# A change to a kernel

A Trainium2 kernel in raw Bass. Each change is traced through the code before it is run; then its result is given, and at the end why.

## The inputs

From the reference program:

~~~python
kernel_name = 'mk_macaron_d1_jaxref_r8_3975e0'
_drawn_inputs = setup_inputs
def setup_inputs(seed: int=0):
    np.random.seed(seed)
    _w = jnp.asarray
    def _L0_attn_setup():
        import jax, jax.numpy as jnp
        import numpy as np
        HEADS = 16
        KV_HEADS = 4
        DIM_HEAD = 128
        DIM = 256
        ROPE_BASE = 10000.0
        def rotate_half(t):
            t1, t2 = jnp.split(t, 2, axis=-1)
            return jnp.concatenate((-t2, t1), axis=-1)
        def apply_rotary(t, cos, sin):
            return t * cos + rotate_half(t) * sin
        key = jax.random.key(seed)
        ks = jax.random.split(key, 6)
        b, n = (4, 128)
        s = 1.0 / np.sqrt(DIM)
        x = jax.random.normal(ks[0], (b, n, DIM), dtype=jnp.float32)
        Wq = jax.random.normal(ks[1], (DIM, HEADS * DIM_HEAD), dtype=jnp.float32) * s
        Wk = jax.random.normal(ks[2], (DIM, KV_HEADS * DIM_HEAD), dtype=jnp.float32) * s
        Wv = jax.random.normal(ks[3], (DIM, KV_HEADS * DIM_HEAD), dtype=jnp.float32) * s
        Wo = jax.random.normal(ks[4], (HEADS * DIM_HEAD, DIM), dtype=jnp.float32) * s
        head_scale = 1.0 + 0.02 * jax.random.normal(ks[5], (1, HEADS, 1, 1), dtype=jnp.float32)
        return {'x': x, 'Wq': Wq, 'Wk': Wk, 'Wv': Wv, 'Wo': Wo, 'head_scale': head_scale}
    _L0_attn_in = _L0_attn_setup()
    def _L0_ffn_setup():
        import jax, jax.numpy as jnp
        import numpy as np
        D_MODEL = 256
        D_EXPERT = 1024
        EPS = 1e-08
        def ternary_quant(w):
            scale = jnp.mean(jnp.abs(w)) + EPS
            q = jnp.clip(jnp.round(w / scale), -1.0, 1.0) * scale
            return w + jax.lax.stop_gradient(q - w)
        key = jax.random.key(seed)
        k_x, k_up, k_gate, k_down = jax.random.split(key, 4)
        std_in = 1.0 / np.sqrt(D_MODEL)
        std_exp = 1.0 / np.sqrt(D_EXPERT)
        return {'x': jax.random.normal(k_x, (4, 256, D_MODEL), dtype=jnp.float32), 'W_up': jax.random.normal(k_up, (D_EXPERT, D_MODEL), dtype=jnp.float32) * std_in, 'W_gate': jax.random.normal(k_gate, (D_EXPERT, D_MODEL), dtype=jnp.float32) * std_in, 'W_down': jax.random.normal(k_down, (D_MODEL, D_EXPERT), dtype=jnp.float32) * std_exp}
    _L0_ffn_in = _L0_ffn_setup()
    _d = {'L0_attn_x': _L0_attn_in['x'], 'L0_attn_Wq': _L0_attn_in['Wq'], 'L0_attn_Wk': _L0_attn_in['Wk'], 'L0_attn_Wv': _L0_attn_in['Wv'], 'L0_attn_Wo': _L0_attn_in['Wo'], 'L0_attn_head_scale': _L0_attn_in['head_scale'], 'L0_ffn_W_up': _L0_ffn_in['W_up'], 'L0_ffn_W_gate': _L0_ffn_in['W_gate'], 'L0_ffn_W_down': _L0_ffn_in['W_down']}
    _x0 = _d['L0_attn_x']
    _d['L0_attn_x'] = jax.random.normal(jax.random.fold_in(jax.random.key(seed), 1), (16, 256, 256), dtype=_x0.dtype)
    del _x0
    return _d
def setup_inputs(seed=0):
    import zlib
    import numpy as np
    out = dict(_drawn_inputs(seed))
    spreads = {}
    factors = {}
    for name, (base, spread) in spreads.items():
        noise = np.random.default_rng([zlib.crc32(name.encode()), seed]).standard_normal(out[name].shape)
        drawn = base * np.exp(spread * noise) if base else spread * noise
        out[name] = jnp.asarray(drawn.astype(out[name].dtype))
    for name, factor in factors.items():
        out[name] = (out[name] * factor).astype(out[name].dtype)
    return out
~~~

## The kernel

This version passes the check below. Parts that the changes do not touch are left out, as marked.

~~~python
from contextlib import ExitStack
import numpy as np
import concourse.bass as bass
from concourse import mybir
F32 = mybir.dt.float32
F16 = mybir.dt.float16
ALU = mybir.AluOpType
ACT = mybir.ActivationFunctionType
AX = mybir.AxisListType
BATCH, SEQ, D = 16, 256, 256
HEADS, KV, DH = 16, 4, 128
E = 1024
TOK = BATCH * SEQ
P = 128
DC = D // P
FC = E // P
TILE = 512
TILES = TOK // TILE
SUB = TILE // P
# ... lines 20 to 30 left out
def program(nc, x, wq, wk, wv, wo, hscale, wu, wg, wd, cos_t, sin_t, out):
    ctx = ExitStack()
    with ctx:
        def sb(name, shape, dt):
            return ctx.enter_context(nc.sbuf_tensor(name, shape, dt))
        def pb(name):
            return ctx.enter_context(nc.psum_tensor(name, [P, 512], F32))
        def sem(name):
            return ctx.enter_context(nc.semaphore(name))
        X = sb("X", [P, TOK // P * D], F32)
# ... lines 41 to 51 left out
        ARENA = sb("ARENA", [P, 8192], F32)
        RQ, RO = ARENA[:, 0:4096], ARENA[:, 4096:8192]
        OH = ARENA[:, 0:2048].bitcast(F16)
        OL = ARENA[:, 2048:4096].bitcast(F16)
        XN7 = ARENA[:, 4096:5120].rearrange("p (t c s d) -> p t c s d", t=2, c=DC, s=2)
# ... lines 57 to 59 left out
        SCR = sb("SCR", [P, 9216], F32)
        RU, RG, RD = X[:, 4096:6144], X[:, 6144:8192], SCR[:, 4096:6144]
        RK, RV = SCR[:, 7168:8192], SCR[:, 8192:9216]
# ... lines 63 to 65 left out
        SG, H32 = pieces(0, 1024, F32, 2), pieces(1024, 2048, F32, 2)
        HH, HL = pieces(2048, 3072, F16, 4), pieces(3072, 4096, F16, 4)
        XN = SCR[:, 6144:7168].rearrange("p (t c s d) -> p t c s d", t=2, c=DC, s=2)
        M1, M2 = pieces(0, 1024, F32, 2), pieces(1024, 2048, F32, 2)
        QF, KF = pieces(3072, 4096, F32, 2), pieces(4096, 5120, F32, 2)
        VH, VL = (ARENA[:, lo:lo + 512].bitcast(F16).rearrange("p (g n) -> p g n", g=2) for lo in (6656, 7168))
        EX = SCR[:, 5632:7168].rearrange("p (b n) -> p b n", b=2)
        PR = ARENA[:, 5120:6656].bitcast(F16).rearrange("p (b n) -> p b n", b=2)
        PT = SCR[:, 7168:8704].bitcast(F16).rearrange("p (b k n) -> p b k n", b=2, k=12)
        XN2 = SCR[:, 8704:9216].rearrange("p (c s d) -> p c s d", c=DC, s=2)
        COS = sb("COS", [P, 256], F32)
        SIN = sb("SIN", [P, 256], F32)
        ST = sb("ST", [P, 4, 6], F32)
# ... lines 79 to 84 stand in the diff
        PSUMS = sb("PSUMS", [P, 4], F32)
        FSC = sb("FSC", [P, 4], F32)
        FHALF = sb("FHALF", [P, 4], F32)
        FNEG = sb("FNEG", [P, 4], F32)
# ... lines 89 to 93 left out
        PMAX = sb("PMAX", [P, 16], F32)
        PM4 = sb("PM4", [P, P], F32)
# ... lines 96 to 99 left out
        AFAC = sb("AFAC", [P, 4], F32)
# ... lines 101 to 105 left out
        RS = sb("RS", [P, 2, 4], F32)
# ... lines 107 to 112 left out
        xin = [sem(f"x_in{i}") for i in range(4)]
        ffn_raw = [sem(f"ffn_raw{i}") for i in range(3)]
        attn_raw, hs_in, tab_in = sem("attn_raw"), sem("hs_in"), sem("tab_in")
        consts = sem("consts_ready")
        neghalf = sem("neghalf_ready")
        ones = sem("ones_ready")
        f_part = [sem(f"f_partial{i}") for i in range(3)]
        tern = [sem(f"ternary_ready{i}") for i in range(3)]
        f_tot, f_sc, less = (sem(n) for n in ("f_total", "f_scales", "tern_cmp"))
        a_sc_dve = sem("a_scale_steps")
# ... lines 123 to 130 stand in the diff
                                            "down_done", "y_done", "x_done")} for l in range(2)]
        half_done, out_done = sem("last_sums_half_done"), sem("out_done")
        proj, swap, mul, add, v_hi, v_lo = (
            sem(n) for n in ("proj_done", "rope_swapped", "rope_mul", "rope_add", "v_hi", "v_lo"))
        s_done, mx, ex, rcp, pn = (
            sem(n) for n in ("scores_done", "max_done", "exp_done", "recip_done", "probs_normed"))
        pt_t = [sem(f"probs_turned{i}") for i in range(2)]
        p_hi, p_lo, o_done, oh, ol = (
            sem(n) for n in ("probs_hi", "probs_lo", "o_done", "o_hi", "o_lo"))
        w_done, x2, a_st, a_mv, a_ve, a_rs, a_xn, a_hi, a_lo, a_x = (
            sem("at_" + n) for n in ("wo_done", "x2", "stats", "meanvar", "vareps", "rstd", "xn", "hi", "lo", "turned"))
        xv = x.rearrange("b (t p) d -> p (b t) d", p=P)
        ov = out.rearrange("b (t p) d -> p (b t) d", p=P)
        XV = X[:, :].rearrange("p (j d) -> p j d", d=D)
        def wait(eng, s, value):
            if not isinstance(value, int) or value > 0:
                eng.wait_ge(s, value)
        def wait_alone(eng, s, value):
            if not isinstance(value, int):
                value = eng.to_reg(value)
                eng.wait_ge(consts, 5)
            eng.wait_ge(s, value)
        BLOCKS = ((0, 128), (128, 384))
        flat = lambda a: a[:, :, :].rearrange("p c n -> p (c n)")
# ... lines 155 to 163 stand in the diff
                cut = lambda a: a[:, :, q * 256:(q + 1) * 256]
                return cut(raw.rearrange("p (c e) -> p c e", c=DC)), cut(t)
# ... lines 166 to 181 stand in the diff
            return XXB[:, bass.ds(2 * n, 2), part * 512 + c * SEQ:part * 512 + (c + 1) * SEQ]
        def x_rows(b, part, c, lo=0, size=SEQ):
            return XX[:, bass.ds(b * 1024 + (part * 512 + c * SEQ + lo), size)]
        def batches(eng, body):
            body(0)
            body(1)
            with eng.Fori(2, BATCH) as b:
                body(b)
            body(BATCH)
        def for_tiles(eng, body):
            body(0)
            with eng.Fori(1, TILES) as n:
                body(n)
        block = ctx.enter_context(nc.Block())
        @block.sync
        def _(sp):
# ... lines 198 to 203 left out
            sp.dma_start(RK, wk.rearrange("(c p) e -> p c e", p=P)).then_inc(attn_raw, 16)
            sp.dma_start(RV, wv.rearrange("(c p) e -> p c e", p=P)).then_inc(attn_raw, 16)
            sp.dma_start(RQ, wq.rearrange("(c p) e -> p c e", p=P)).then_inc(attn_raw, 16)
            sp.dma_start(RO, wo.rearrange("(h p) d -> p h d", p=P)).then_inc(attn_raw, 16)
            def turn_norm(q, tile, turned):
                if isinstance(q, int):
                    sp.wait_ge(ln_lo, q)
                else:
                    ready = sp.to_reg(q)
                    sp.wait_ge(consts, 5)
                    sp.wait_ge(ln_lo, ready)
                sp.dma_start_transpose(XX[:, bass.ds(tile * 2048, 2048)].rearrange("p (k n) -> p k n", n=P),
                                       NHL[:, :, :, :].rearrange("p t m n -> p (t m n)")).then_inc(ln_x[turned], 16)
# ... lines 217 to 235 left out
            def batch(b):
                for i in range(PAIRS):
                    if real(b, i, 3):
                        e, par = PAIRS * b + i - 3, (i - 3) % 2
                        if isinstance(e, int):
                            sp.wait_ge(p_lo, e + 1)
                            wait(sp, o_done, e - 1)
# ... lines 243 to 254 left out
            with sp.Fori(0, TILES - 1) as n:
                sp.wait_ge(ff[1]["x_done"], n * SUB + SUB)
                sp.dma_start(ov[:, bass.ds(n * SUB, SUB), :], XV[:, bass.ds(n * SUB, SUB), :]).then_inc(out_done, 16)
            for half in range(2):
                j = TOK // P - SUB + 2 * half
                sp.wait_ge(ff[1]["x_done"], j + 2)
# ... lines 261 to 263 left out
        def _(gp):
            gp.memset(NEGHALF[:, :], -0.5).then_inc(neghalf, 1)
            gp.memset(PMAX[:, :], 0.0).then_inc(consts, 1)
            gp.memset(IDF[:, :], 0.0).then_inc(consts, 1)
            gp.memset(MASK[:, :], 0.0).then_inc(consts, 1)
            gp.wait_ge(consts, 3)
            gp.affine_select(out=IDF[:, :], in_=IDF[:, :], compare_op=ALU.not_equal, fill=1.0, base=0,
                             pattern=[[-1, P]], channel_multiplier=1).then_inc(consts, 1)
            gp.affine_select(out=MASK[:, P:2 * P], in_=MASK[:, P:2 * P], compare_op=ALU.is_ge, fill=MASKED, base=0,
                             pattern=[[-1, P]], channel_multiplier=1).then_inc(consts, 1)
            gp.memset(ONES[:, :], 1.0).then_inc(ones, 1)
            gp.memset(PM4[:, :], 0.0).then_inc(ones, 1)
            def rstd(q):
                wait(gp, ln_xn, 4 * q)
                wait_alone(gp, ln_mv, 4 * q + 4)
# ... lines 279 to 291 stand in the diff
            def rope_add(r, m, dst, scored):
                wait(gp, s_done, scored)
                gp.wait_ge(mul, r + 1)
                gp.tensor_tensor(dst, M1[:, m, :], M2[:, m, :], ALU.add).then_inc(add, 1)
            def rows_rstd(e):
                wait_alone(gp, a_mv, 2 * e + 2)
                gp.tensor_scalar(VE[:, 0:2], MV[:, 0:2, 1], 1.0 / LNS ** 2, EPS / LNS ** 2, ALU.mult, ALU.add).then_inc(a_ve, 1)
                gp.wait_ge(a_ve, e + 1)
                gp.tensor_tensor(RSTD[:, 0:2], VE[:, 0:2], NEGHALF[:, 0:2], ALU.pow).then_inc(a_rs, 1)
            def norm(e, par):
                wait_alone(gp, rcp, e + 1)
                for hh in range(2):
                    for blk, (lo, hi) in enumerate(BLOCKS):
                        c, lo, hi = 2 * hh + blk, 384 * hh + lo, 384 * hh + hi
                        last = gp.tensor_scalar(EX[:, par, lo:hi], EX[:, par, lo:hi], RI[:, par, c:c + 1], PS, ALU.mult, ALU.mult)
                last.then_inc(pn, 1)
            def batch(b):
                for i in range(PAIRS):
# ... lines 310 to 312 left out
                    if real(b, i, 0):
                        if k == 0:
                            if isinstance(b, int) and b + i == 0:
                                gp.wait_ge(ff[0]["down_done"], FC * TILES - 2)
                            rope_add(r - 1, 1 - m, KF[:, g, :], 8 * u - 8)
                        if isinstance(b, int) and b + i == 0:
                            gp.wait_ge(ff[0]["down_done"], FC * TILES)
# ... lines 320 to 322 left out
                    if i == 0 and ends(b) is not None:
                        rows_rstd(ends(b))
                    if isinstance(b, int) and (b, i) == (0, 1):
                        rstd(2 * TILES - 1)
# ... lines 327 to 339 stand in the diff
            act.dma_start(COS[:, :], cos_t).then_inc(tab_in, 16)
            act.dma_start(SIN[:, :], sin_t).then_inc(tab_in, 16)
            def first_hi():
# ... lines 343 to 384 stand in the diff
                act.copy(NHL2[:, 0, :], XN2.rearrange("p c s d -> p (c s d)")).then_inc(a_hi, 1)
            act.wait_ge(neghalf, 1)
            act.activation(WARM[:, 0:1], NEGHALF[:, 0:1], ACT.Silu)
            act.wait_ge(ffn_raw[0], 16)
            act.activation(flat(TU), RU, ACT.Abs, accum_out=PSUMS[:, 0:1]).then_inc(f_part[0], 1)
            first_hi()
# ... lines 391 to 401 stand in the diff
                    last = act.copy(M2[d:d + 64, m, :], PJ[m][s:s + 64, :])
                last.then_inc(swap, 1)
            def batch(b):
                for i in range(PAIRS):
                    g, k = divmod(i, 4)
                    u, t = 2 * b + g, PAIRS * b + i
                    if real(b, i, 0):
                        r, m = 5 * u + 1 + k, (5 * g + 1 + k) % 2
                        if k == 0:
                            act.wait_ge(proj, 6 * u + 1)
                            if isinstance(b, int) and b + i == 0:
                                act.wait_ge(ff[0]["hl_done"], FC * TILES - 1)
                            rope_swap(r - 1, 1 - m)
                        act.wait_ge(proj, 6 * u + 2 + k)
                        if isinstance(b, int) and b + i == 0:
                            act.wait_ge(ff[0]["hl_done"], FC * TILES)
# ... lines 418 to 420 left out
                    if real(b, i, 2):
                        e, par = t - 2, i % 2
                        wait(act, p_lo, e - 1)
                        for hh in range(2):
                            act.wait_ge(mx, 2 * e + hh + 1)
                            for blk, (lo, hi) in enumerate(BLOCKS):
                                c = 2 * hh + blk
                                last = act.activation(EX[:, par, 384 * hh + lo:384 * hh + hi], SBK[hh][:, lo:hi], ACT.Exp, bias=NM[:, par, c:c + 1],
                                                      scale=-1.0, accum_out=RS[:, par, c:c + 1])
                            last.then_inc(ex, 1)
                    if real(b, i, 3):
                        e, par = t - 3, (i - 3) % 2
                        act.wait_ge(pn, e + 1)
                        wait(act, pt_t[par], 16 * (4 * b + (i - 3) // 2))
                        act.copy(PR[:, par, 0:768], EX[:, par, :]).then_inc(p_hi, 1)
                    if k == 3 and real(b, i, 0):
                        act.wait_ge(proj, 6 * u + 6)
                        wait(act, o_done, 4 * u - 4)
                        act.mul(VH[:, g, :], RB[:, :], VS).then_inc(v_hi, 1)
                    if real(b, i, 5):
                        e = t - 5
                        act.wait_ge(o_done, e + 1)
                        h = 2 * ((i - 5) % PAIRS) * SEQ
                        act.mul(OH[:, h:h + 2 * SEQ], OB[(i - 5) % 2][:, :], 1.0 / PS).then_inc(oh, 1)
# ... lines 445 to 453 stand in the diff
                for s in range(SUB):
                    pe.wait_ge(ln_xn, s + 1)
                for c in range(DC):
                    for s in range(SUB):
                        last = pe.transpose(TB[c][:, s * P:(s + 1) * P], XN[:, s // 2, c, s % 2, :], IDF[:, :])
                    last.then_inc(ln_t0, 1)
            def keep_warm(times):
                for _ in range(times):
                    pe.matmul(GB[1][:, 0:P], IDF[:, :], IDF[:, :], start=True, stop=True)
            def total(i):
                if i == 0:
                    pe.wait_ge(ones, 1)
# ... lines 466 to 469 left out
            def largest():
                pe.wait_ge(ones, 2)
                pe.wait_ge(a_part, 11)
                pe.transpose(TB[0][:, 0:P], PM4[:, :], IDF[:, :]).then_inc(a_turn, 1)
            def largest_everywhere():
                pe.wait_ge(a_diag, 2)
                pe.matmul(AMAX, ONES[:, :], AMD[:, :], start=True, stop=True).then_inc(a_tot, 1)
            def up(layer, n, f):
# ... lines 478 to 482 left out
                wait(pe, s["silu_done"], j - 1)
# ... lines 484 to 492 left out
                wait(pe, s["h_done"], j - 1)
# ... lines 494 to 498 left out
            def down(layer, n, f):
# ... lines 500 to 502 left out
                if f == 0:
                    wait(pe, s["x_done"], SUB * n - SUB // 2 if not isinstance(n, int) or n > 0 else 0)
# ... lines 505 to 509 left out
                for sub in range(SUB):
                    if f == 0 and sub == SUB // 2:
                        wait(pe, s["x_done"], SUB * n)
# ... lines 513 to 518 left out
                last.then_inc(s["down_done"], 1)
            def pairs(dst, lh, ll, rh, rl, n, start, stop):
                todo = [(l, r, c) for l, r in ((lh, rh), (lh, rl), (ll, rh)) for c in range(n)]
                for x, (l, r, c) in enumerate(todo):
# ... lines 523 to 525 left out
            def project_qk(dst, wh, wl, h0, b):
                for hh in range(2):
                    w = slice((h0 + hh) * DH, (h0 + hh + 1) * DH)
                    last = pairs(dst[:, hh * SEQ:(hh + 1) * SEQ], lambda c: wh[:, c, w], lambda c: wl[:, c, w],
                                 lambda c: x_rows(b, 0, c), lambda c: x_rows(b, 1, c), DC, hh == 0, hh == 1)
                last.then_inc(proj, 1)
            def ffn(layer, n, prev):
                for f in range(FC):
# ... lines 534 to 541 stand in the diff
                        pe.wait_ge(ln_x[1], 16 * (TILES - 1))
                        project_qk(PJ[0], WKH, WKL, 0, 0)
                    if f >= LAG:
                        down(layer, n, f - LAG)
                    elif prev:
                        down(layer, n - 1, f + FC - LAG)
            pe.wait_ge(consts, 5)
            keep_warm(20)
            first_turn()
            total(0)
# ... lines 552 to 569 stand in the diff
                    last = pairs(dst[:, j * 256:(j + 1) * 256], lambda c: x_rows(b, 0, c, j * P, P), lambda c: x_rows(b, 1, c, j * P, P),
                                 lambda c: WVH[:, c, w], lambda c: WVL[:, c, w], DC, j == 0, j == 1)
                last.then_inc(proj, 1)
            def scores(t, i, u):
                pe.wait_ge(add, 5 * u + i % 4 + 2)
                g, kv = i // 4, i % 4 // 2
                for hh in range(2):
                    wait(pe, ex, 2 * t + hh - 1)
                    bk = SBK[hh]
                    for blk, (lo, hi) in enumerate(BLOCKS):
                        last = pe.matmul(bk[:, lo:hi], QF[:, i % 2, hh * SEQ + blk * P:hh * SEQ + (blk + 1) * P],
                                         KF[:, g, kv * SEQ:kv * SEQ + hi - lo], start=blk == 0, stop=blk == 1,
                                         skip_group_check=True)
                    last.then_inc(s_done, 1)
            def values(t, i, u, done):
                g, kv = i // 4, i % 4 // 2
                pe.wait_ge(v_lo, u + 1)
                wait(pe, ol, t - 1)
# ... lines 588 to 598 left out
            def output(b, i):
                pe.wait_ge(ol, PAIRS * (b - 1) + i + 1)
                if i == 0:
                    wait(pe, x2, 2 * (b - 1))
# ... lines 603 to 609 left out
            def batch(b):
                for i in range(PAIRS):
# ... lines 612 to 635 left out
                    if real(b, i, 0) and k == 3:
                        wait(pe, v_lo, u)
                        if isinstance(b, int) and b == 0:
                            pe.wait_ge(ln_x[0], 16 * (TILES - 1))
# ... lines 640 to 651 left out
        def _(ve):
            def stats(q, tile):
                for s in range(SUB):
                    ve.bn_stats(ST[:, s, :], X[:, bass.ds(tile * (SUB * D) + s * D, D)]).then_inc(ln_st, 1)
                for s in range(SUB):
                    wait_alone(ve, ln_st, 4 * q + s + 1)
                    ve.bn_aggr(MV[:, s, :], ST[:, s, :]).then_inc(ln_mv, 1)
            def center(q, tile, rows=XN):
                ve.wait_ge(ln_rs, q + 1)
                if isinstance(q, int) and q == 1:
                    ve.wait_ge(ln_t0, DC)
                else:
                    wait(ve, ln_lo, q - 1)
                for s in range(SUB):
                    ve.tensor_scalar(rows[:, s // 2, :, s % 2, :], X[:, bass.ds(tile * (SUB * D) + s * D, D)].rearrange("p (c d) -> p c d", c=DC),
                                     MV[:, s, 0:1], RSTD[:, s:s + 1], ALU.subtract, ALU.mult).then_inc(ln_xn, 1)
            def first_lo():
                for c in range(DC):
                    ve.wait_ge(ln_xh0, c + 1)
                    ve.tensor_tensor(x_tile(0, 1, c), TB[c][:, :].rearrange("p (t n) -> p t n", t=2), x_tile(0, 0, c),
                                     ALU.subtract).then_inc(ln_xl0, 1)
            def norm_lo(q, rows=XN):
                ve.wait_ge(ln_hi, q)
                ve.tensor_tensor(NHL[:, :, 1, :], rows.rearrange("p t c s d -> p t (c s d)"), NHL[:, :, 0, :],
                                 ALU.subtract).then_inc(ln_lo, 1)
            def residual(layer, tile):
                s = ff[layer]
                last = layer == 1 and isinstance(tile, int) and tile == TILES - 1
                if last:
                    ve.wait_ge(half_done, 1)
                else:
                    ve.wait_ge(s["down_done"], FC * tile + FC)
                for sub in range(SUB):
                    if last and sub == 2:
                        ve.wait_ge(s["down_done"], FC * TILES)
# ... lines 687 to 693 stand in the diff
                    ve.wait_ge(s["silu_done"], j + 1)
                    ve.wait_ge(s["g_done"], j + 1)
# ... lines 696 to 745 stand in the diff
                        ternary_scale(i)
                        ternary_piece(i, 0)
                        if i == 0:
                            first_lo()
                else:
                    for i, q in TERNARY[f]:
# ... lines 752 to 754 left out
            def ternary_piece(i, q):
                raw, t = quarter(i, q)
                ve.tensor_scalar(t, raw, FNEG[:, i:i + 1], None, ALU.is_lt).then_inc(less, 1)
                ve.wait_ge(less, ORDER.index((i, q)) + 1)
                ve.scalar_tensor_tensor(t, raw, FHALF[:, i:i + 1], t, ALU.is_gt, ALU.subtract).then_inc(tern[i], 1)
            def ternary_scale(i):
# ... lines 761 to 768 left out
                if i == 0:
                    ve.reciprocal(FREC[:, 0:1], FSC[:, 0:1]).then_inc(f_sc, 1)
                    ve.wait_ge(f_sc, 2)
                    ve.tensor_scalar(CS[:, :], FREC[:, 0:1], HSC, None, ALU.mult).then_inc(f_sc, 1)
                if i == 1:
                    ve.tensor_tensor(CY0[:, :], FSC[:, 0:1], FSC[:, 1:2], ALU.mult).then_inc(f_sc, 1)
                    ve.wait_ge(f_sc, 5)
                if i == 2:
                    ve.tensor_tensor(CY[:, :], CY0[:, :], FSC[:, 2:3], ALU.mult).then_inc(f_sc, 1)
                    ve.wait_ge(f_sc, 7)
            def diagonal():
                ve.wait_ge(a_turn, 1)
                ve.tensor_reduce(AMC[:, :], TB[0][:, 0:P], AX.X, ALU.max).then_inc(a_diag, 1)
                ve.wait_ge(a_diag, 1)
                ve.tensor_scalar(AMD[:, :], IDF[:, 0:4], AMC[:, 0:1], None, ALU.mult).then_inc(a_diag, 1)
            def scales():
                ve.wait_ge(a_tot, 1)
                ve.tensor_scalar(AMG[:, :], AMAX, WMIN, None, ALU.max).then_inc(a_sc_dve, 1)
                ve.wait_ge(a_sc_dve, 1)
                ve.reciprocal(AREC[:, :], AMG[:, :])
                ve.tensor_tensor(SCQ0[:, :], AMG[:, 0:1], AMG[:, 1:2], ALU.mult)
                ve.tensor_tensor(CW0[:, :], AMG[:, 2:3], AMG[:, 3:4], ALU.mult).then_inc(a_sc_dve, 1)
                ve.wait_ge(a_sc_dve, 2)
                ve.tensor_scalar(SCQ[:, :], SCQ0[:, :], -DH ** -0.5 / (WTOP * LNS * QS) ** 2, None, ALU.mult)
                ve.tensor_scalar(CW[:, :], CW0[:, :], 1.0 / (VS * WTOP * LNS * WTOP), None, ALU.mult)
                ve.tensor_scalar(AFAC[:, :], AREC[:, :], WTOP, None, ALU.mult).then_inc(a_sc, 1)
            ve.wait_ge(xin[0], 16)
            stats(0, 0)
            ve.wait_ge(consts, 5)
            center(0, 0)
            ternary(-1)
# ... lines 800 to 812 stand in the diff
                ve.wait_ge(swap, r + 1)
                two = lambda a: a.rearrange("p (h n) -> p h n", h=2)
                for dst, src, tb in ((M1[:, m, :], PJ[m][:, :], COS), (M2[:, m, :], M2[:, m, :], SIN)):
                    last = ve.tensor_tensor(two(dst), two(src), tb[:, :].unsqueeze(1).to_broadcast([P, 2, SEQ]), ALU.mult)
                last.then_inc(mul, 1)
            def batch(b):
                for i in range(PAIRS):
# ... lines 820 to 839 left out
                    if real(b, i, 6):
                        ve.wait_ge(oh, t - 5)
                        h = 2 * ((i - 6) % PAIRS) * SEQ
                        ve.scalar_tensor_tensor(OL[:, h:h + 2 * SEQ], OB[(i - 6) % 2][:, :], 1.0 / PS, OH[:, h:h + 2 * SEQ],
                                                ALU.mult, ALU.subtract).then_inc(ol, 1)
                    if real(b, i, 2):
                        ve.wait_ge(ex, 2 * e + 2)
                        wait(ve, pn, e - 1)
                        ve.reciprocal(RI[:, par, :], RS[:, par, :]).then_inc(rcp, 1)
                    if real(b, i, 3):
                        ve.wait_ge(p_hi, t - 2)
                        par = (i - 3) % 2
                        ve.tensor_tensor(PR[:, par, 768:1536], EX[:, par, :], PR[:, par, 0:768], ALU.subtract).then_inc(p_lo, 1)
                    if k == 3 and real(b, i, 0):
                        ve.wait_ge(v_hi, u + 1)
                        ve.scalar_tensor_tensor(VL[:, g, :], RB[:, :], VS, VH[:, g, :], ALU.mult, ALU.subtract).then_inc(v_lo, 1)
# ... lines 856 to 863 left out
                    if isinstance(b, int) and (b, i) == (0, 1):
                        ve.wait_ge(ff[0]["x_done"], SUB * TILES)
# ... lines 866 to 868 left out
            def rows_residual(e):
                ve.wait_ge(w_done, e + 1)
                for j in range(2):
                    rows = X[:, bass.ds(e * (2 * D) + j * D, D)]
                    ve.scalar_tensor_tensor(rows, WB[:, j * 256:(j + 1) * 256], CW[:, 0:1], rows, ALU.mult, ALU.add).then_inc(x2, 1)
            def rows_stats(e):
                for j in range(2):
                    wait_alone(ve, x2, 2 * e + j + 1)
                    ve.bn_stats(ST[:, j, :], X[:, bass.ds(e * (2 * D) + j * D, D)]).then_inc(a_st, 1)
                for j in range(2):
                    wait_alone(ve, a_st, 2 * e + j + 1)
                    ve.bn_aggr(MV[:, j, :], ST[:, j, :]).then_inc(a_mv, 1)
            def rows_center(e):
                ve.wait_ge(a_rs, e + 1)
                wait(ve, a_lo, e)
                for j in range(2):
                    ve.tensor_scalar(XN2[:, :, j, :], X[:, bass.ds(e * (2 * D) + j * D, D)].rearrange("p (c d) -> p c d", c=DC),
                                     MV[:, j, 0:1], RSTD[:, j:j + 1], ALU.subtract, ALU.mult).then_inc(a_xn, 1)
            def rows_lo(e):
                ve.wait_ge(a_hi, e + 1)
                ve.tensor_tensor(NHL2[:, 1, :], XN2.rearrange("p c s d -> p (c s d)"), NHL2[:, 0, :],
                                 ALU.subtract).then_inc(a_lo, 1)
            def last_rows(f):
                if f == 1:
                    rows_center(BATCH - 1)
                if f == 3:
                    rows_lo(BATCH - 1)
# ... lines 896 to 904 stand in the diff
    ang = (np.arange(SEQ, dtype=np.float32)[None, :] * inv[:, None]).astype(np.float32)
    c, s = np.cos(ang), np.sin(ang)
    c, s = np.float32(QS) * c.astype(np.float32), np.float32(QS) * s.astype(np.float32)
    return np.concatenate([c, c]), np.concatenate([-s, s])
def kernel(**inputs):
# ... lines 910 to 913 left out
    get = lambda n: np.asarray(inputs[n])
    data = {
        "x": get("L0_attn_x"), "wq": get("L0_attn_Wq"), "wk": get("L0_attn_Wk"), "wv": get("L0_attn_Wv"),
        "wo": get("L0_attn_Wo"), "hscale": np.broadcast_to(get("L0_attn_head_scale").reshape(1, HEADS), (P, HEADS)),
# ... lines 918 to 921 left out
    for name, a in data.items():
        arrays["in_" + name] = np.ascontiguousarray(a)
        args.append(nc.dram_tensor("in_" + name, a.shape, mybir.dt.from_np(a.dtype), kind="ExternalInput").ap())
    args.append(nc.dram_tensor("out", (BATCH, SEQ, D), F32, kind="ExternalOutput").ap())
    program(nc, *args)
    return run(nc, [arrays], core_ids=[0]).results[0]["out"]
~~~

## The check

Each version is built for the chip and then run in the instruction-level simulator with its race detector on. The run must end, and the outputs must be finite and agree with the reference within bounds. A version can fail by a data race, a semaphore race, a deadlock, NaN or inf, wrong values, a read of memory that it has not written, or a refusal by the build. The simulator fills memory that was never written with NaN and refuses most reads of bytes that still belong to an earlier tile. The race detector takes semaphore waits and drains, with what follows from them, as order. Queue order serves between TensorE's matmuls and transposes, except in the row-tile case below; on another engine it does not order a compute instruction's write after an earlier compute instruction's read, whatever the distance. It also counts as data races, when nothing orders them, two engines on one PSUM bank and 32-partition quadrant, reads included; two matmuls from different row tiles of one tiling mode into one bank and quadrant; and two Pool instructions in which different Q7 cores both read or both write the same 16 partitions, the cores being counted from each operand's start partition. A wait on an engine's compute instruction covers its earlier compute instructions. Most reads of SBUF or PSUM bytes last written under another tensor's name are refused, padding included.

## Change 1, to the kernel above

~~~diff
--- before.py
+++ after.py
@@ -79,6 +79,7 @@
         MV = sb("MV", [P, 4, 2], F32)
         VE = sb("VE", [P, 4], F32)
         RSTD = sb("RSTD", [P, 4], F32)
+        NB = sb("NB", [P, 4], F32)
         NEGHALF = sb("NEGHALF", [P, 4], F32)
         WARM = sb("WARM", [P, 2], F32)
         HS = sb("HS", [P, HEADS], F32)
@@ -123,8 +124,8 @@
         hs_mul, a_part, a_tot, a_sc = sem("wo_head_scaled"), sem("a_partial"), sem("a_total"), sem("a_scales")
         a_turn, a_diag = sem("a_partial_turned"), sem("a_diagonal")
         w_hi, w_ready = sem("w_hi"), sem("attn_weights_ready")
-        ln_st, ln_mv, ln_ve, ln_rs, ln_xn, ln_hi, ln_lo = (
-            sem("ln_" + n) for n in ("stats", "meanvar", "vareps", "rstd", "xn", "hi", "lo"))
+        ln_st, ln_mv, ln_ve, ln_rs, ln_nb, ln_xn, ln_hi, ln_lo = (
+            sem("ln_" + n) for n in ("stats", "meanvar", "vareps", "rstd", "bias", "xn", "hi", "lo"))
         ln_x = [sem(f"ln_turned{i}") for i in range(2)]
         ln_t0, ln_xh0, ln_xl0 = (sem("ln_first_" + n) for n in ("turned", "xh", "xl"))
         ff = [{n: sem(f"{n}_{l}") for n in ("u_done", "g_done", "silu_done", "h_done", "hh_done", "hl_done",
@@ -155,9 +156,11 @@
         CUTS = [(RQ, WQH, WQL, 1024, 0), (RK, WKH, WKL, 256, 1), (RV, WVH, WVL, 256, 2), (RO, WOH, WOL, 1024, 3)]
         CUT0 = 4
         LAG = 3
-        TERNARY = {-1: [(0, 0), (1, 0)], 0: [(0, 1), (1, 1)], 1: [(0, 2), (2, 0)], 2: [(1, 2)], 3: [(0, 3), (2, 1)],
-                   4: [(1, 3)], 5: [(2, 2)], 6: [(2, 3)]}
+        TERNARY = {-1: [(0, 0), (1, 0)], 0: [(0, 1), (1, 1), (0, 2)], 1: [(2, 0)], 2: [(2, 1), (1, 2)], 4: [(0, 3), (1, 3)],
+                   5: [(2, 2)], 7: [(2, 3)]}
         ORDER = [q for f in TERNARY for q in TERNARY[f]]
+        MAXIMA = {9: [(1, 0)], 13: [(0, 1)], 15: [(0, 0)], 18: [(2, 0), (3, 0)], 20: [(0, 2)], 21: [(3, 3)], 22: [(0, 3), (3, 1)],
+                  29: [(3, 2)]}
         def quarter(i, q):
             raw, t = ((RU, TU), (RG, TG), (RD, TD))[i]
             if i < 2:
@@ -166,16 +169,22 @@
             return raw[:, q * 512:(q + 1) * 512], flat(t)[:, q * 512:(q + 1) * 512]
         def real(b, i, lag):
             return not isinstance(b, int) or 0 <= PAIRS * b + i - lag < STEPS
-        def ln_jobs(n):
-            if isinstance(n, int) and n == 0:
-                return [(-1, 1, 2, 3, 1, 1)]
-            if isinstance(n, int) and n == TILES - 1:
-                return [(3, 4, 4, 5, 2 * n, n - 1)]
-            return [(3, 4, 4, 5, 2 * n, n + 1), (6, 7, 7, FC, 2 * n + 1, n - 1)]
-        def turned_ahead(n, f0):
-            if isinstance(n, int) and n == 0:
-                return 0, 0
-            return (1, n) if f0 == 3 else (0, n)
+        NORMS = {}
+        def norm_job(q, tile, stats, bias, center, hi, lo):
+            for work, piece in (("stats", stats), ("bias", bias), ("center", center), ("hi", hi), ("lo", lo)):
+                NORMS.setdefault((work, piece), []).append((q, tile))
+        norm_job(1, 1, -1, 1, 2, 3, 3)
+        for n in range(1, TILES):
+            at = FC * n
+            if n < TILES - 1:
+                norm_job(2 * n, n + 1, at, at + 2, at + 3, at + 3, at + 3)
+                norm_job(2 * n + 1, n - 1, at + 4, at + 6, at + 7, at + 9, at + 9)
+            else:
+                norm_job(2 * n, n - 1, at + 3, at + 5, at + 6, at + 6, at + 7)
+        def norms(work, n, f):
+            return NORMS.get((work, FC * n + f), ())
+        def turned_ahead(q):
+            return (q + 1) % 2, q // 2
         def ends(b):
             return None if isinstance(b, int) and not 0 <= b - 2 < BATCH else b - 2
         def x_tile(n, part, c):
@@ -279,13 +288,13 @@
                 gp.tensor_scalar(VE[:, :], MV[:, :, 1], 1.0 / LNS ** 2, EPS / LNS ** 2, ALU.mult, ALU.add).then_inc(ln_ve, 1)
                 gp.wait_ge(ln_ve, q + 1)
                 gp.tensor_tensor(RSTD[:, :], VE[:, :], NEGHALF[:, :], ALU.pow).then_inc(ln_rs, 1)
-            def ffn(layer, n, jobs):
+            def ffn(layer, n):
                 s = ff[layer]
                 for f in range(FC):
                     gp.wait_ge(s["hh_done"], FC * n + f + 1)
                     gp.tensor_tensor(HL[:, f % 4, :], H32[:, f % 2, :], HH[:, f % 4, :], ALU.subtract).then_inc(s["hl_done"], 1)
-                    for f0, _, _, _, q, _ in jobs:
-                        if f == f0:
+                    if layer == 0:
+                        for q, _ in norms("stats", n, f):
                             rstd(q)
                     if layer == 1 and isinstance(n, int) and n == 0 and f == 0:
                         rows_rstd(BATCH - 1)
@@ -327,13 +336,10 @@
             gp.wait_ge(neghalf, 1)
             rstd(0)
             rstd(1)
-            for n in range(CUT0):
-                ffn(0, n, ln_jobs(n))
-            with gp.Fori(CUT0, TILES - 1) as n:
-                ffn(0, n, ln_jobs(n))
-            ffn(0, TILES - 1, ln_jobs(TILES - 1))
+            for n in range(TILES):
+                ffn(0, n)
             batches(gp, batch)
-            for_tiles(gp, lambda n: ffn(1, n, []))
+            for_tiles(gp, lambda n: ffn(1, n))
         @block.scalar
         def _(act):
             act.dma_start(HS[:, :], hscale).then_inc(hs_in, 16)
@@ -343,42 +349,61 @@
                 for c in range(DC):
                     act.wait_ge(ln_t0, c + 1)
                     act.copy(x_tile(0, 0, c), TB[c][:, :].rearrange("p (t n) -> p t n", t=2)).then_inc(ln_xh0, 1)
+            def norm_center(q, tile):
+                act.wait_ge(ln_nb, q)
+                if q == 1:
+                    act.wait_ge(ln_t0, DC)
+                else:
+                    act.wait_ge(ln_lo, q - 1)
+                for s in range(SUB):
+                    act.activation(XN[:, s // 2, :, s % 2, :], X[:, tile * (SUB * D) + s * D:tile * (SUB * D) + (s + 1) * D].rearrange("p (c d) -> p c d", c=DC),
+                                   ACT.Identity, bias=NB[:, s:s + 1], scale=RSTD[:, s:s + 1]).then_inc(ln_xn, 1)
             def norm_hi(q, turned, times, rows=XN):
                 act.wait_ge(ln_xn, 4 * q + 4)
                 wait(act, ln_x[turned], 16 * times)
                 act.copy(NHL[:, :, 0, :], rows.rearrange("p t c s d -> p t (c s d)")).then_inc(ln_hi, 1)
-            def ffn(layer, n, jobs):
+            def high(layer, n, f):
+                s = ff[layer]
+                j = FC * n + f
+                act.wait_ge(s["h_done"], j + 1)
+                wait(act, s["down_done"], j - 3)
+                act.copy(HH[:, f % 4, :], H32[:, f % 2, :]).then_inc(s["hh_done"], 1)
+            def ffn(layer, n):
                 s = ff[layer]
                 for f in range(FC):
                     j = FC * n + f
                     act.wait_ge(s["u_done"], j + 1)
                     wait(act, s["h_done"], j - 1)
                     act.activation(SG[:, f % 2, :], UB[f % 2][:, :], ACT.Silu, scale=SU16[:, 0:1]).then_inc(s["silu_done"], 1)
-                    if layer == 0 and isinstance(n, int) and n + f == 0:
+                    if layer == 0 and n + f == 0:
                         act.wait_ge(ffn_raw[2], 16)
                         act.activation(flat(TD), RD, ACT.Abs, accum_out=PSUMS[:, 2:3]).then_inc(f_part[2], 1)
-                    act.wait_ge(s["h_done"], j + 1)
-                    wait(act, s["down_done"], j - 3)
-                    act.copy(HH[:, f % 4, :], H32[:, f % 2, :]).then_inc(s["hh_done"], 1)
-                    for f0, _, fh, _, q, tile in jobs:
-                        if f == fh:
-                            norm_hi(q, *turned_ahead(n, f0))
+                    if f > 0:
+                        high(layer, n, f - 1)
+                    elif not isinstance(n, int) or n > 0:
+                        high(layer, n - 1, FC - 1)
                     if layer == 0:
+                        for q, tile in norms("center", n, f):
+                            norm_center(q, tile)
+                        for q, tile in norms("hi", n, f):
+                            norm_hi(q, *turned_ahead(q))
                         weights(n, f)
                     if layer == 1 and isinstance(n, int) and n == 0 and f == 3:
                         rows_hi(BATCH - 1)
             def weights(n, f):
-                if isinstance(n, int) and n == 1:
-                    if f == 0:
+                h = FC * n + f - 10
+                if 0 <= h < HEADS // 2:
+                    if h == 0:
                         act.wait_ge(hs_in, 16)
                         act.wait_ge(attn_raw, 64)
-                    for h in range(2 * f, 2 * f + 2):
+                    for h in range(2 * h, 2 * h + 2):
                         act.mul(RO[:, h * D:(h + 1) * D], RO[:, h * D:(h + 1) * D], HS[:, h:h + 1]).then_inc(hs_mul, 1)
-                if (not isinstance(n, int) or n >= CUT0) and f in (0, 2, 3, 4):
-                    act.wait_ge(a_sc, 1)
-                    raw, hi, _, size, c = CUTS[(0, 2, 3, 4).index(f)]
-                    cols = bass.ds((n - CUT0) * size, size)
-                    act.mul(flat(hi)[:, cols], raw[:, cols], AFAC[:, c:c + 1]).then_inc(w_hi, 1)
+                for i, piece in enumerate((2, 2, 5, 6)):
+                    if n >= CUT0 and f == piece:
+                        act.wait_ge(a_sc, 1)
+                        raw, hi, _, size, c = CUTS[i]
+                        cols = slice((n - CUT0) * size, (n - CUT0 + 1) * size)
+                        act.mul(flat(hi)[:, cols], raw[:, cols], AFAC[:, c:c + 1]).then_inc(w_hi, 1)
             def rows_hi(e):
                 act.wait_ge(a_xn, 2 * e + 2)
                 wait(act, a_x, 16 * e)
@@ -391,11 +416,9 @@
             act.wait_ge(ffn_raw[1], 16)
             act.activation(flat(TG), RG, ACT.Abs, accum_out=PSUMS[:, 1:2]).then_inc(f_part[1], 1)
             act.wait_ge(f_sc, 1)
-            for n in range(CUT0):
-                ffn(0, n, ln_jobs(n))
-            with act.Fori(CUT0, TILES - 1) as n:
-                ffn(0, n, ln_jobs(n))
-            ffn(0, TILES - 1, ln_jobs(TILES - 1))
+            for n in range(TILES):
+                ffn(0, n)
+            high(0, TILES - 1, FC - 1)
             def rope_swap(r, m):
                 wait(act, add, r - 1)
                 for d, s in ((0, 64), (64, 0)):
@@ -445,9 +468,10 @@
                     if i == 2 and ends(b) is not None:
                         rows_hi(ends(b))
                     if isinstance(b, int) and (b, i) == (0, 3):
-                        norm_hi(2 * TILES - 1, 0, TILES - 1, XN7)
+                        norm_hi(2 * TILES - 1, *turned_ahead(2 * TILES - 1), XN7)
             batches(act, batch)
-            for_tiles(act, lambda n: ffn(1, n, []))
+            for_tiles(act, lambda n: ffn(1, n))
+            high(1, TILES - 1, FC - 1)
         @block.tensor
         def _(pe):
             def first_turn():
@@ -534,8 +558,10 @@
                     up(layer, n, f)
                     if layer == 0 and isinstance(n, int) and n + f == 0:
                         total(2)
-                    if layer == 0 and isinstance(n, int) and (n, f) == (CUT0 - 1, FC - 1):
+                    if layer == 0 and (n, f) == (CUT0 - 1, FC - 1):
                         largest()
+                    if layer == 0 and (n, f) == (CUT0, 0):
+                        largest_everywhere()
                     if layer == 0 and isinstance(n, int) and (n, f) == (TILES - 1, FC - 1):
                         pe.wait_ge(w_ready, 4 * len(CUTS))
                         pe.wait_ge(ff[0]["silu_done"], FC * TILES - 1)
@@ -552,18 +578,12 @@
             keep_warm(8)
             total(1)
             ffn(0, 0, False)
-            for n in range(1, CUT0):
+            for n in range(1, TILES):
                 if n == 1:
                     pe.wait_ge(ln_x[1], 16)
                 else:
                     pe.wait_ge(ln_x[0], 16 * (n - 1))
                 ffn(0, n, True)
-            largest_everywhere()
-            with pe.Fori(CUT0, TILES - 1) as n:
-                pe.wait_ge(ln_x[0], 16 * n - 16)
-                ffn(0, n, True)
-            pe.wait_ge(ln_x[0], 16 * (TILES - 2))
-            ffn(0, TILES - 1, True)
             def project_v(dst, b, g):
                 for j in range(2):
                     w = slice(g * 256, g * 256 + 256)
@@ -687,7 +707,10 @@
                     rows = X[:, bass.ds(tile * (SUB * D) + sub * D, D)]
                     ve.scalar_tensor_tensor(rows, YB[sub // 2][:, (sub % 2) * D:(sub % 2 + 1) * D], CY[:, 0:1], rows,
                                             ALU.mult, ALU.add).then_inc(s["x_done"], 1)
-            def ffn(layer, n, jobs, prev):
+            def norm_bias(q):
+                ve.wait_ge(ln_rs, q + 1)
+                ve.scalar_tensor_tensor(NB[:, :], MV[:, :, 0], -1.0, RSTD[:, :], ALU.mult, ALU.mult).then_inc(ln_nb, 1)
+            def ffn(layer, n, prev):
                 s = ff[layer]
                 for f in range(FC):
                     j = FC * n + f
@@ -696,50 +719,46 @@
                     wait(ve, s["hl_done"], j - 1)
                     ve.scalar_tensor_tensor(H32[:, f % 2, :], SG[:, f % 2, :], CS[:, 0:1], GB[f % 2][:, :],
                                             ALU.mult, ALU.mult).then_inc(s["h_done"], 1)
-                    if layer == 0 and isinstance(n, int) and n == 0 and f in TERNARY:
+                    if layer == 0 and n == 0 and f in TERNARY:
                         ternary(f)
                     if layer == 1 and isinstance(n, int) and n == 0:
                         last_rows(f)
-                    if layer == 0 and f == 0 and (not isinstance(n, int) or n > 1):
-                        norm_lo(2 * n - 1)
+                    if layer == 0:
+                        for q, _ in norms("lo", n, f):
+                            norm_lo(q)
                     if f == LAG - 1 and prev:
                         residual(layer, n - 1)
-                    for f0, fc, _, fl, q, tile in jobs:
-                        if f == f0:
-                            if f0 == 6 or isinstance(n, int) and n == TILES - 1:
-                                wait_alone(ve, s["x_done"], SUB * n)
+                    if layer == 0:
+                        for q, tile in norms("stats", n, f):
+                            if tile < n:
+                                ve.wait_ge(s["x_done"], SUB * tile + SUB)
                             stats(q, tile)
-                        if f == fc:
-                            center(q, tile)
-                        if f == fl:
-                            norm_lo(q)
-                    if layer == 0:
+                        for q, _ in norms("bias", n, f):
+                            norm_bias(q)
                         weights(n, f)
             def weights(n, f):
-                if isinstance(n, int):
-                    maxima = {(1, 0): [(1, 0)], (1, 1): [(2, 0)], (1, 4): [(0, 1)], (1, 5): [(0, 0)], (2, 1): [(0, 2), (0, 3)], (2, 5): [(3, 0)],
-                              (3, 1): [(3, 1), (3, 2)], (3, 5): [(3, 3)]}
-                    for w, piece in maxima.get((n, f), ()):
-                        ve.wait_ge(attn_raw, 64)
-                        if w == 3:
-                            ve.wait_ge(hs_mul, 4 * piece + 4)
-                        ve.tensor_reduce(PMAX[:, 4 * piece + w:4 * piece + w + 1], (RQ, RK, RV, RO)[w][:, piece * 1024:(piece + 1) * 1024],
-                                         AX.X, ALU.max, apply_absolute_value=True).then_inc(a_part, 1)
-                    if (n, f) == (CUT0 - 1, 5):
-                        ve.wait_ge(a_part, 10)
-                        ve.wait_ge(ones, 2)
-                        ve.tensor_reduce(PM4[:, 0:4], PMAX[:, :].rearrange("p (j w) -> p w j", w=4), AX.X, ALU.max).then_inc(a_part, 1)
-                    if (n, f) == (CUT0 - 1, 6):
-                        diagonal()
-                    if (n, f) == (CUT0 - 1, 7):
-                        scales()
-                if (not isinstance(n, int) or n >= CUT0) and f in (1, 3, 4, 5):
-                    i = (1, 3, 4, 5).index(f)
-                    raw, hi, lo, size, c = CUTS[i]
-                    cols = bass.ds((n - CUT0) * size, size)
-                    ve.wait_ge(w_hi, (n - CUT0) * len(CUTS) + i + 1)
-                    ve.scalar_tensor_tensor(flat(lo)[:, cols], raw[:, cols], AFAC[:, c:c + 1],
-                                            flat(hi)[:, cols], ALU.mult, ALU.subtract).then_inc(w_ready, 1)
+                piece = FC * n + f
+                for w, part in MAXIMA.get(piece, ()):
+                    ve.wait_ge(attn_raw, 64)
+                    if w == 3:
+                        ve.wait_ge(hs_mul, 4 * part + 4)
+                    ve.tensor_reduce(PMAX[:, 4 * part + w:4 * part + w + 1], (RQ, RK, RV, RO)[w][:, part * 1024:(part + 1) * 1024],
+                                     AX.X, ALU.max, apply_absolute_value=True).then_inc(a_part, 1)
+                if piece == max(MAXIMA):
+                    ve.wait_ge(a_part, 10)
+                    ve.wait_ge(ones, 2)
+                    ve.tensor_reduce(PM4[:, 0:4], PMAX[:, :].rearrange("p (j w) -> p w j", w=4), AX.X, ALU.max).then_inc(a_part, 1)
+                if (n, f) == (CUT0 - 1, FC - 1):
+                    diagonal()
+                if (n, f) == (CUT0, 0):
+                    scales()
+                for i, at in enumerate((2, 5, 6, 7)):
+                    if n >= CUT0 and f == at:
+                        raw, hi, lo, size, c = CUTS[i]
+                        cols = slice((n - CUT0) * size, (n - CUT0 + 1) * size)
+                        ve.wait_ge(w_hi, (n - CUT0) * len(CUTS) + i + 1)
+                        ve.scalar_tensor_tensor(flat(lo)[:, cols], raw[:, cols], AFAC[:, c:c + 1],
+                                                flat(hi)[:, cols], ALU.mult, ALU.subtract).then_inc(w_ready, 1)
             def ternary(f):
                 if f == -1:
                     for i in range(2):
@@ -800,13 +819,10 @@
             ve.wait_ge(xin[1], 16)
             ve.wait_ge(ln_rs, 1)
             stats(1, 1)
-            for n in range(CUT0):
+            for n in range(TILES):
                 if 0 < n < 3:
                     ve.wait_ge(xin[n + 1], 16)
-                ffn(0, n, ln_jobs(n), n > 0)
-            with ve.Fori(CUT0, TILES - 1) as n:
-                ffn(0, n, ln_jobs(n), True)
-            ffn(0, TILES - 1, ln_jobs(TILES - 1), True)
+                ffn(0, n, n > 0)
             ve.wait_ge(tab_in, 32)
             def rope_mul(r, m):
                 wait(ve, add, r - 1)
@@ -896,9 +912,9 @@
             batches(ve, batch)
             rows_residual(BATCH - 1)
             rows_stats(BATCH - 1)
-            ffn(1, 0, [], False)
+            ffn(1, 0, False)
             with ve.Fori(1, TILES) as n:
-                ffn(1, n, [], True)
+                ffn(1, n, True)
             residual(1, TILES - 1)
 def rotary_tables():
     inv = (1.0 / np.float32(10000.0) ** (np.arange(0, DH, 2, dtype=np.float32) / np.float32(DH))).astype(np.float32)
~~~

### Trace

1. Hunks in order.
- NB [P,4] F32 is added (16 bytes per partition), with semaphore ln_nb.
- TERNARY is reordered; MAXIMA replaces the old maxima dict.
- ln_jobs becomes norm_job/NORMS; turned_ahead takes q.
- Pool ffn calls rstd at the stats piece, and layer 0 is unrolled.
- ScalarE gains norm_center (X, RSTD, NB to XN, ln_xn). The HH copy becomes high(), one piece later, with a tail call per layer. The head-scale and cut pieces move.
- TensorE: largest_everywhere moves to (4,0), after up.
- VectorE gains norm_bias; stats, lo, maxima, diagonal, scales and cuts move.

2. Ternary order. ORDER is (0,0),(1,0),(0,1),(1,1),(0,2),(2,0),(2,1),(1,2),(0,3),(1,3),(2,2),(2,3), matching issue order, so `wait_ge(less, ORDER.index(...)+1)` holds. Each matrix still gets quarters 0..3 in order. Are they in time? Up at piece 4 needs quarter 2: (0,2) follows piece 0 and (1,2) follows piece 2. Up at 6 needs quarter 3, issued after piece 4. Down(4) is issued at step 7 and needs (2,2) after piece 5; down(6), at piece 9, needs (2,3) after piece 7. The exact waits of up and down are left out, but no producer comes after its consumer.

3. high() delay. ScalarE at j issues silu(j), then high(j-1). VectorE h(j) waits `hl_done, j-1`, that is hl(j-2), hence hh(j-2), which ScalarE issues after silu(j-1). silu(j-1) needs h_done j-2. No cycle. high(j) waits down_done j-3, covering down(j-4), the reader of its HH slot; that down is issued at TensorE step j-1, which needs silu and h up to j-3 and hl(j-4), and, where it is a later tile's first down, the residual issued after h(j-2). No cycle. Does h(j) overwrite H32 under high(j-2)? hl(j-2) followed hh(j-2), so the wait on hl_done covers both readers. In layer 1's loop, f=0 takes `high(layer, n - 1, FC - 1)` with n from 1; slots 3 and 1 are static and the waits are expressions of the existing kind. body(0) skips f=0. Tails: high(0,7,7) and high(1,7,7) give hh_done 64, so Pool's last hl and the last downs run.

4. M2 shares H32's columns and is written by ScalarE after ScalarE's own read in high. Queue order does not serve there. rope_swap(0,0) waits `hl_done` 63, covering hh(62) and slot 0; slot 1 waits 64. Closed.

5. Norm schedule. q=1: bias 1, center 2, hi 3, lo 3, with stats(1,1) and rstd(1) still explicit. n=1: q=2 stats 8, bias 10, center 11, hi/lo 11; q=3 stats 12, bias 14, center 15, hi/lo 17. n=2: q=4 stats 16, bias 18, center 19. Middle n=5: q=10 from 40, q=11 stats 44 to lo 49. n=6: q=13 lo 57. Last: q=14 stats 59, bias 61, center/hi 62, lo 63. ln_nb reaches q at norm_bias(q), since q=0 has none, so `act.wait_ge(ln_nb, q)` is exact.

6. Can stats(4) at 16 overwrite MV while norm_bias(3), issued at 14 on the same engine, reads it? VectorE queue order does not count. lo(3) at 17 comes too late to help. But ScalarE waits ln_nb 3 at piece 15, before issuing silu(16), and VectorE at piece 16 waits silu_done 17. That chain covers norm_bias(3). For odd q the even lo at at+3 precedes stats at at+4 with an ln_hi wait. For q=14, lo(13) at 57 precedes 59. ST's earlier readers are covered by ln_mv, then ln_rs, which norm_bias waited on.

7. RSTD and NB. Pool rstd(q) waits ln_xn 4q, so center(q-1) has finished and, through ln_nb, so has norm_bias(q-1). NB's next write waits ln_rs q+1, hence the same ln_xn. norm_bias reads MV after ln_rs, which followed Pool's ln_mv wait, so VectorE's own bn_aggr result is fenced. Each byte of NB is written first.

8. XN on ScalarE. q=1 waits ln_t0 2, so the transposes are done; later q waits ln_lo q-1, covering norm_lo, and ln_hi before it covers norm_hi. norm_hi reads ScalarE's own writes after `ln_xn, 4q+4`. Is ln_xn, now incremented by two engines, ambiguous? VectorE gives 4 for q=0; ScalarE starts after ln_nb 1, whose rstd(1) waited ln_xn 4; 56 follow, making 60. VectorE's q=15 needs rstd(15), which waits 60. Every step is ordered.

9. X. ScalarE reads tile n+1 after ln_nb, after VectorE waited on xin and ran stats. Odd jobs read tile n-1 after `x_done` 4n, produced by residual at f=2 before stats at f=4. The next residual on tile n+1 follows later silu waits. No uncovered write appears.

10. NHL. turned_ahead(2n) is (1,n) and of 2n+1 is (0,n), the old values; q=1 gives (0,0) and q=15 gives (0,7). ln_lo reaches q, as turn_norm waits. TensorE tile n needs even q=2(n-1), whose lo is at piece 8(n-1)+3, so ln_x[0] 16(n-1) arrives. The synchronous caller lines are partly left out; q-to-tile pairing is unchanged.

11. Blocking. At 8n+3 ScalarE waits norm_bias at 8n+2, behind residual(n-1). That needs down(n-1,7), issued by TensorE at (n,2), needing hl of (n-1,7), whose hh ScalarE issued at (n,0). ln_rs needs hl(8n), whose hh comes at 8n+1. Everything precedes.

12. Weights. Head scaling h=0..7 at pieces 10..17; `range(2*h, 2*h+2)` is evaluated before h is rebound. RO part 0 is at 18, part 3 at 21: hs_mul 16 comes at 17. MAXIMA has ten entries covering RQ 0-3, RK, RV, RO 0-3, plus PM4: a_part 11. largest follows up(3,7), diagonal VectorE (3,7), largest_everywhere up(4,0), scales VectorE (4,0): alternating without a cycle. AMAX's bank is left out; in the earlier order it was written with tile 3's YB sums open and read after h(31), while up(4,0) does not wait for that read, so it could be neither YB nor up's even banks.

13. Cuts. ScalarE order 0,1 at f=2, 2 at 5, 3 at 6; VectorE at 2,5,6,7 waits (n-4)*4+i+1. Sixteen w_ready for `4 * len(CUTS)`. a_sc at (4,0) precedes (4,2), and AFAC's own-engine read is fenced by w_hi.

14. Values and legality. Identity with scale RSTD and bias -mean*RSTD equals (x-mean)*RSTD up to rounding; the Trainium skill gives ScalarE per-partition pointer scale and bias. The [P,4] VectorE operands lie in SBUF from partition 0. Layer-1 row norms: rows_center at f=1 waits Pool after hl(0), whose hh is at ScalarE piece 1, which needs u(1) and h(0).

15. No fault was found. The riskiest new access is bn_aggr rewriting MV after norm_bias; `act.wait_ge(ln_nb, q)` before the silu that VectorE awaits closes it. The remaining doubt is in the omitted up, down and bank lines. The forecast is a pass.

Verdict before the run: it passes the check (chance of passing: 85 in 100).

### Result

The version passed the check. It also gave the right result on a Trainium2 chip.

## Why change 1 passed

A near version deadlocked:

~~~text
DeadlockException: Deadlock detected!
simulate(): machine quiescent with 68 timeline(s) still parked — deadlock:
  core 0 I-101: parked on SemWait { wait: SyncWait { sync_type: semaphore, id: 138, ant_name: Some("ln_lo"), wait_mode: sem_ge_imm, wait_value: Some(14), wait_reg: None }, receive_overhead_ns: 0 }
  core 0 I-1460: parked on SemWait { wait: SyncWait { sync_type: semaphore, id: 171, ant_name: Some("max_done"), wait_mode: sem_ge_imm, wait_value: Some(3), wait_reg: None }, receive_overhead_ns: 8 }
[cut]
~~~

From that version to this one:

~~~diff
--- before.py
+++ after.py
@@ -179,6 +179,7 @@
             if n < TILES - 1:
                 norm_job(2 * n, n + 1, at, at + 2, at + 3, at + 3, at + 3)
-            norm_job(2 * n + 1 if n < TILES - 1 else 2 * n, n - 1, at + 4, at + 6, at + 7, at + 9, at + 9)
-        LAST_NORM = 2 * TILES - 2
+                norm_job(2 * n + 1, n - 1, at + 4, at + 6, at + 7, at + 9, at + 9)
+            else:
+                norm_job(2 * n, n - 1, at + 3, at + 5, at + 6, at + 6, at + 7)
         def norms(work, n, f):
             return NORMS.get((work, FC * n + f), ())
~~~

The easiest place to break is the tail of the norm table. `norms` looks up `FC * n + f`, and the layer-0 loops ask only for pieces 0 to 63 (n and f each reach 7). An entry above 63 is silently skipped.

The near version gave the last tile `at + 9` for hi and lo too. With n = 7, `at` is 56, so q = 14 had stats at 60, bias at 62 and center at 63, but hi and lo at 65. Jobs q = 1 to 13 each raise `ln_lo` once, so it stops at 13. The message shows `ln_lo` parked on 14. Likely that is `sp.wait_ge(ln_lo, q)` in `turn_norm` for q = 14; `wait(ve, ln_lo, q - 1)` for q = 15 asks for the same value. The park on `max_done` is likely a result: VectorE, which probably supplies it (the lines that raise it are left out), would stall in the first attention batch at that q = 15 wait.

The passing line `norm_job(2 * n, n - 1, at + 3, at + 5, at + 6, at + 6, at + 7)` places them at 59, 61, 62, 62 and 63, so `ln_lo` reaches 14. The bound comes from the code; the missing count comes from the message. The chip run separately gave the right result.

The trace in hindsight. The forecast was right. Step 5 decided it: "center/hi 62, lo 63" keeps the last job inside the 64 pieces, and step 10 ties `ln_lo` to q. Neither says that a later piece would be dropped; the near run shows that. Step 12 could only rule out some banks for `AMAX` from the earlier order, because its definition is left out, and steps 2 and 10 rested on partly omitted up, down and caller lines. The run found no conflict there, but it does not show which bank `AMAX` uses. The doubt about `MV` in step 6 is settled for this version.

To carry over. When loop-relative work is moved into a table keyed by absolute piece, check that every last-tile entry falls on a piece that the loops actually visit, and count the semaphore it should raise up to its last wait.
